# A change to a kernel

A Trainium2 kernel in raw Bass for eight cores. Each change is traced through the code before it is run; then its result is given, and at the end why.

## The inputs

From the reference program:

~~~python
kernel_name = 'mk_decoder_preln_d2_seqx_r8_5d44d4'
~~~

The reference program's inputs, by name, type and shape, before any split over the cores:

~~~text
x: float32 [128, 64, 128]
ctx_1024: float32 [128, 64, 128]
L0_attn_Wq: float32 [128, 128]
L0_attn_Wk: float32 [128, 128]
L0_attn_Wv: float32 [128, 128]
L0_attn_Wo: float32 [128, 128]
L0_xattn_igate_w: float32 [8, 384]
L0_xattn_igate_b: float32 [8]
L0_xattn_fgate_w: float32 [8, 384]
L0_xattn_fgate_b: float32 [8]
L0_xattn_ln_scale: float32 [128]
L0_ffn_gate_w: float32 [8, 128]
L0_ffn_W1: float32 [8, 192, 128]
L0_ffn_W2: float32 [8, 128, 96]
L0_ffn_Ws1: float32 [384, 128]
L0_ffn_Ws2: float32 [128, 192]
L1_attn_ln_gamma: float32 [128]
L1_attn_ln_beta: float32 [128]
L1_attn_Wq: float32 [128, 128]
L1_attn_bq: float32 [128]
L1_attn_Wk: float32 [128, 128]
L1_attn_bk: float32 [128]
L1_attn_Wv: float32 [128, 128]
L1_attn_bv: float32 [128]
L1_attn_Wo: float32 [128, 128]
L1_attn_bo: float32 [128]
L1_xattn_Wq: float32 [128, 128]
L1_xattn_bq: float32 [128]
L1_xattn_Wk: float32 [128, 128]
L1_xattn_bk: float32 [128]
L1_xattn_Wv: float32 [128, 128]
L1_xattn_bv: float32 [128]
L1_xattn_Wo: float32 [128, 128]
L1_xattn_bo: float32 [128]
L1_ffn_wg1: float32 [128, 32]
L1_ffn_bg1: float32 [32]
L1_ffn_wg2: float32 [32, 40]
L1_ffn_bg2: float32 [40]
L1_ffn_We: float32 [20, 128, 128]
L1_ffn_be: float32 [20, 128]
~~~

## The kernel

This version passes the check below. Parts that the changes do not touch are left out, as marked.

~~~python
import concourse.bass as bass
from concourse import mybir
from contextlib import ExitStack
fp32 = mybir.dt.float32
bf16 = mybir.dt.bfloat16
ALU = mybir.AluOpType
ACT = mybir.ActivationFunctionType
AX = mybir.AxisListType
CORES = 8
P = 128
SEQ = 64
BPT = P // SEQ
D = 128
LN_EPS = 1e-5
TG = 2
NB = TG * BPT
TOK = TG * P
def only(n, count):
    return (n,) if 0 <= n < count else ()
class Stage:
    pass
class Bank:
    def __init__(self, ap):
        self.ap, self.left = ap, None
    def claim(self, pe):
        if self.left:
            pe.wait_ge(*self.left)
class Idle:
    def __init__(self, g):
        self.zeros, self.set = g.sb("idle_zeros", [P, P], bf16), g.sem("idle_set")
    def setup_pool(self, pool):
        pool.memset(self.zeros[:, :], 0.0).then_inc(self.set, 1)
    def work(self, pe, bank, count):
        bank.claim(pe)
        for _ in range(count):
            pe.matmul(bank.ap, self.zeros[:, :], self.zeros[:, :].unsqueeze(1).to_broadcast([P, 4, P]), start=True, stop=True)
class Tables:
    EXP_LN, SILU, GELU = "natural_log_exp_and_others", "silu_and_others", "gelu_and_others"
    def __init__(self):
        self.now = None
    def use(self, act, name):
        if self.now != name:
            act.preload_act_table_set(name)
        self.now = name
class LayerNorm:
    def __init__(self, g, name, tiles, by_pool=(), twice=False):
        self.eps, self.tables, self.by_pool, self.twice = g.ln_eps, g.tables, by_pool, twice
        self.roots_of = 2 if twice else 1
        if by_pool:
            self.v, self.halves = (g.sb(f"{name}_{k}", [P, self.roots_of, TG]) for k in ("shifted", "halves"))
            self.halves_set = g.sem(name + "_halves_set")
        self.st = g.sb(name + "_st", [P, tiles, 6])
        self.mv = g.sb(name + "_mv", [P, tiles, 2])
        self.log = g.sb(name + "_log", [P, self.roots_of, tiles])
        self.rstd = g.sb(name + "_rstd", [P, self.roots_of, tiles])
        self.step, self.root_step = g.sem(name + "_step"), g.sem(name + "_root_step")
        self.seen = self.rooted = 0
    def setup_pool(self, pool):
        if self.by_pool:
            pool.memset(self.halves[:, :, :], -0.5).then_inc(self.halves_set, 1)
    def statistics(self, dve, tiles):
        for n, rows in tiles:
            dve.bn_stats(self.st[:, n, :], rows).then_inc(self.step, 1)
        for k, (n, rows) in enumerate(tiles):
            dve.wait_ge(self.step, 2 * TG * self.seen + k + 1)
            dve.bn_aggr(self.mv[:, n, :], self.st[:, n, :]).then_inc(self.step, 1)
        self.seen += 1
    def roots(self, act, first):
        q = slice(first, first + TG)
        while self.rooted in self.by_pool:
            self.rooted += 1
        self.tables.use(act, Tables.EXP_LN)
        act.wait_ge(self.step, 2 * TG * (self.rooted + 1))
        act.activation(self.log[:, 0, q], self.mv[:, q, 1], ACT.Ln, bias=self.eps[:, 0:1]).then_inc(self.root_step, 1)
        if self.twice:
            act.activation(self.log[:, 1, q], self.mv[:, q, 1], ACT.Ln, bias=self.eps[:, 1:2], scale=1.0 + LN_EPS).then_inc(self.root_step, 1)
        act.wait_ge(self.root_step, self.steps_before(self.rooted) + self.roots_of)
        act.activation(self.rstd[:, :, q], self.log[:, :, q], ACT.Exp, scale=-0.5).then_inc(self.root_step, 1)
        self.rooted += 1
    def powers(self, pool, first, call):
        q = slice(first, first + TG)
        v = self.v
        step = self.steps_before(call)
        pool.wait_ge(self.step, 2 * TG * (call + 1))
        pool.tensor_scalar(v[:, 0, :], self.mv[:, q, 1], LN_EPS, None, ALU.add).then_inc(self.root_step, 1)
        if self.twice:
            pool.tensor_scalar(v[:, 1, :], self.mv[:, q, 1], 1.0 + LN_EPS, LN_EPS * LN_EPS, ALU.mult, ALU.add).then_inc(self.root_step, 1)
        pool.wait_ge(self.halves_set, 1)
        pool.wait_ge(self.root_step, step + self.roots_of)
        pool.tensor_tensor(self.rstd[:, :, q], v[:, :, :], self.halves[:, :, :], ALU.pow).then_inc(self.root_step, 1)
    def steps_before(self, call):
        return (self.roots_of + 1) * call
    def wait_roots(self, dve, j):
        dve.wait_ge(self.root_step, self.steps_before(j + 1))
    def mean(self, n):
        return self.mv[:, n, 0:1]
    def scale(self, n):
        return self.rstd[:, 0, n:n + 1]
def group_rows(g, j):
    return [(n, g.x[:, n, :]) for n in range(TG * j, TG * j + TG)]
def linear_attention(g):
    HD = 8
    NH = D // HD
    KVW = D + NH
    EVERY = 2
    NORM, PROJECT, ROPE, SUMS, OUT, WEIGH, FINAL, ADD = 1, 2, 3, 4, 5, 6, 7, 8
    N = g.tiles // TG
    BY_DVE = 2
# ... lines 109 to 120 left out
    at = g.sb("la_at", [P, TG, D])
    atT = g.sb("la_atT", [D, TOK])
    qkv_b, kv_b, o_b, y_b = g.main[0:TG], g.main[2:2 + TG], g.main[4], g.main[5]
    xnT_b, qT_b = g.front
# ... lines 125 to 134 left out
    s.x_ready = lambda j: (x_new, j + 1)
    s.added = lambda j: EVERY * j + ADD
    def group(t, lag):
        return only((t - lag) // EVERY, N) if (t - lag) % EVERY == 0 else ()
    def setup_pool(pool):
        pool.memset(vo[:, :, :, :], 0.0).then_inc(ones_set, 1)
        pool.wait_ge(ones_set, 1)
        for b in range(BPT):
            pool.memset(vo[SEQ * b:SEQ * b + SEQ, :, b, D:KVW], 1.0).then_inc(ones_set, 1)
        pool.wait_ge(ones_set, 1 + BPT)
    def normalise(engine, t, groups):
        for j in group(t, NORM):
            if j in groups:
                ln.wait_roots(engine, j)
                if j >= 1:
                    engine.wait_ge(xnT_ready, j)
                for k in range(TG):
                    engine.tensor_scalar(xn[:, k, :], g.x[:, TG * j + k, :], ln.mean(TG * j + k), ln.scale(TG * j + k),
                                         ALU.subtract, ALU.mult).then_inc(xn_done, 1)
    def pe(pe, t):
        for j in group(t, PROJECT):
            pe.wait_ge(xnT_done, j + 1)
            for k in range(TG):
                qkv_b[k].claim(pe)
                mm = pe.matmul(qkv_ps[:, k, :], xnT[:, P * k:P * k + P], wqkv[:, :], start=True, stop=True)
                qkv_b[k].left = (v_done, BPT * (j + 1))
            mm.then_inc(qkv_done, 1)
        for j in group(t, SUMS):
            pe.wait_ge(qk_done, j + 1)
            qT_b.claim(pe)
            for k in range(TG):
                mm = pe.transpose(qT_ps[:, P * k:P * k + P], qk[:, k, 0:D], g.ident[:, :])
            mm.then_inc(qT_ready, 1)
            qT_b.left = (qT_done, j + 1)
            pe.wait_ge(v_done, BPT * (j + 1))
            if j == 0:
                pe.wait_ge(ones_set, 1 + BPT)
            for k in range(TG):
                kv_b[k].claim(pe)
                mm = pe.matmul(kv_ps[:, k, :, :], qk[:, k, D:2 * D], vo[:, k, :, :], start=True, stop=True)
                kv_b[k].left = (kvm_done, j + 1)
            mm.then_inc(kv_sum, 1)
        for j in group(t, FINAL):
            pe.wait_ge(atT_done, j + 1)
            if j == 0:
                pe.wait_ge(g.early, 16 * g.EARLY)
            y_b.claim(pe)
            for k in range(TG):
                mm = pe.matmul(y_ps[:, D * k:D * k + D], atT[:, P * k:P * k + P], wo[:, :], start=True, stop=True)
            mm.then_inc(y_done, 1)
            y_b.left = (x_new, j + 1)
        for j in group(t, NORM):
            pe.wait_ge(xn_done, TG * j + TG)
            xnT_b.claim(pe)
            for k in range(TG):
                mm = pe.transpose(xnT_ps[:, P * k:P * k + P], xn[:, k, :], g.ident[:, :])
            mm.then_inc(xnT_ready, 1)
            xnT_b.left = (xnT_done, j + 1)
        for j in group(t, OUT):
            pe.wait_ge(qT_done, j + 1)
            pe.wait_ge(kvm_done, j + 1)
            o_b.claim(pe)
            for k in range(TG):
                for h in range(BPT):
                    r = slice(SEQ * h, SEQ * h + SEQ)
                    mm = pe.matmul(o_ps[r, k, :], qT[:, P * k + SEQ * h:P * k + SEQ * h + SEQ], kvm[:, k, h, :], start=True, stop=True)
            mm.then_inc(o_done, 1)
            o_b.left = (at_done, j + 1)
        for j in group(t, WEIGH):
            pe.wait_ge(at_done, j + 1)
            y_b.claim(pe)
            for k in range(TG):
                mm = pe.transpose(y_ps[:, P * k:P * k + P], at[:, k, :], g.ident[:, :])
            mm.then_inc(atT_ready, 1)
            y_b.left = (atT_done, j + 1)
    def act(act, t):
        for j in group(t, FINAL):
# ... lines 212 to 234 left out
        for j in group(t, ROPE):
            act.wait_ge(ones_set, 1 + BPT)
            act.wait_ge(rope_ab, 2 * j + 2)
            if j >= 1:
# ... lines 239 to 242 left out
    def pool(pool, t):
        normalise(pool, t, range(BY_DVE, N))
        for j in group(t, ROPE):
            pool.wait_ge(rope_ab, 2 * j + 2)
            av = ra[:, :, :].rearrange("p t (n two) -> p (t n) two", two=2)
            bv = rb[:, :, :].rearrange("p t (n two) -> p (t n) two", two=2)
            pool.tensor_tensor(av, av, bv[:, :, ::-1], ALU.add).then_inc(rope_sum, 1)
# ... lines 250 to 286 left out
def mlstm(g, x_ready):
    N, ROWS = g.tiles // TG, g.tiles * BPT
    NH, HD = 8, 16
    HP = NH // 2
    VW = HD + 1
    BANKS = 4
    IDLE = 2
    STEPS = dict(stats=9, roots=8, k_turn=8, norm=7, k_copy=7, q_turn=6, q_copy=5, gates=4, masks=4, logs=3, scans=2, args=1,
                 floor_turn=1, floor_exp=0, values=0)
    FIRST_STEPS = {**STEPS, **dict(stats=6, roots=6, k_turn=7, norm=5, k_copy=6, q_turn=5, q_copy=4)}
    SECOND_STEPS = {**STEPS, **dict(stats=8)}
    EXP, WEIGH, VALUES = 1, 2, 3
    LAST = NB + VALUES
# ... lines 300 to 320 left out
    row_b, out_b = g.main[0:BANKS], g.main[4:6]
    f0, f1 = g.front
# ... lines 323 to 333 left out
    VB_SET = 1 + 4
    s.x_ready = lambda j: (x_new, j + 1)
    s.prep = FIRST_STEPS["stats"]
    by_row = lambda m: m.rearrange("p (b t) -> p b t", b=NB)
    def prepared(t, step):
        steps = lambda j: FIRST_STEPS if j == 0 else SECOND_STEPS if j == 1 else STEPS
        return [j for j in range(N) if t == NB * j - steps(j)[step]]
    def setup_pool(pool):
        ln_h.setup_pool(pool)
        pool.memset(vB[:, :, :, :, :, :], 0.0).then_inc(vB_set, 1)
        pool.wait_ge(vB_set, 1)
        for u in range(2):
            for h2 in range(2):
                pool.memset(vB[SEQ * h2:SEQ * h2 + SEQ, u, :, :, h2, HD:VW], 1.0).then_inc(vB_set, 1)
        pool.wait_ge(vB_set, VB_SET)
# ... lines 349 to 435 left out
            ln.roots(act, TG * j)
        for j in only((t - LAST - 1) // NB, N - 1) if (t - LAST - 1) % NB == 0 else ():
            ln_h.roots(act, 0)
    def pe(pe, t):
        for r in only(t, ROWS):
            j, u, b, bank = r // NB, r // NB % 2, r % NB, row_b[r % BANKS]
            if b == 0:
                pe.wait_ge(qG_done, HP * j + HP)
                pe.wait_ge(kE_done, 2 * j + 2)
                pe.wait_ge(argL_done, 2 * j + 2)
                pe.wait_ge(argR_done, HP * j + HP)
            g.idle.work(pe, bank, IDLE)
            pe.matmul(s_ps[r % BANKS], kE[:, u, b, :, :], qG[:, u, :, SEQ * b:SEQ * b + SEQ], start=True, stop=True)
            pe.matmul(e_ps[r % BANKS], argL[:, u, b, :, :], argR[:, u, b, :, :], start=True, stop=False)
            pe.matmul(e_ps[r % BANKS], g.ident16[:, :], causal[:, :].unsqueeze(1).to_broadcast([P, HP, SEQ]),
                      start=False, stop=True).then_inc(scores_ready, 1)
            bank.left = (c_done, r + 1)
        for r in only(t - VALUES, ROWS):
            j, u, b, n = r // NB, r // NB % 2, r % NB, r // BPT
            q = slice(SEQ * (r % BPT), SEQ * (r % BPT) + SEQ)
            pe.wait_ge(c_done, r + 1)
            if b == 0:
                pe.wait_ge(vB_done, 2 * j + 2)
            if r % BPT == 0:
                out_b[n % 2].claim(pe)
            for hp in range(HP):
                mm = pe.matmul(out_ps[n % 2][q, 2 * VW * hp:2 * VW * hp + 2 * VW], cT[:, r % BANKS, hp, :],
                               vB[:, u, b, hp, :, :], start=True, stop=True)
            mm.then_inc(pv_done, 1)
            out_b[n % 2].left = (h_done, 2 * j + 2)
        for j in prepared(t, "floor_turn"):
            pe.wait_ge(gate_step, j * 6 + 6)
            f0.claim(pe)
            for k in range(TG):
                mm = pe.transpose(fl_ps[:, k, :], floor[:, P * k:P * k + P], g.ident[0:NH, 0:NH])
            mm.then_inc(fl_ready, 1)
            f0.left = (fl_done, j + 1)
        for j in prepared(t, "gates"):
            if j == 0:
                pe.wait_ge(casts_done, 2)
                pe.wait_ge(g.mid, 16)
            pe.wait_ge(qT_done, j + 1)
            pe.wait_ge(kT_done, j + 1)
            f0.claim(pe)
            pe.matmul(gate_ps[0:40, :], wg[:, 0, :], qT[:, :], start=True, stop=False)
            pe.matmul(gate_ps[0:40, :], wgc[:, :], kT[:, :], start=False, stop=True).then_inc(gates_ready, 1)
            f0.left = (gate_step, j * 6 + 4)
        for j in prepared(t, "q_turn"):
            pe.wait_ge(q_done, TG * j + TG)
            f1.claim(pe)
            for k in range(TG):
                mm = pe.transpose(qT_ps[:, P * k:P * k + P], q_tok[:, k, :], g.ident[:, :])
            mm.then_inc(qT_in_ps, 1)
            f1.left = (qT_done, j + 1)
        for j in prepared(t, "k_turn"):
            if j == 0:
                pe.wait_ge(g.ctx_in, 16 * g.CTX_LOADS)
            f1.claim(pe)
            for k in range(NB):
                mm = pe.transpose(kT_ps[:, SEQ * k:SEQ * k + SEQ], g.ctx_rows[0:SEQ, NB * j + k, :], g.ident[0:SEQ, 0:SEQ])
            mm.then_inc(kT_in_ps, 1)
            f1.left = (kT_done, j + 1)
# ... lines 498 to 513 left out
    def dve(dve, t):
# ... lines 515 to 534 left out
        for j in prepared(t, "stats"):
            dve.wait_ge(*x_ready(j))
            ln.statistics(dve, group_rows(g, j))
            if j == 0:
# ... lines 539 to 566 left out
            if j >= 1:
                dve.wait_ge(fl_ready, j)
            dve.wait_ge(gate_step, j * 6 + 5)
            dve.tensor_tensor(floor[:, :], cs[:, :], cm[:, :], ALU.add).then_inc(gate_step, 1)
    s.pe, s.act, s.pool, s.dve, s.setup_pool = pe, act, pool, dve, setup_pool
    return s
def router(g, name, hidden, x_ready):
    if hidden:
        ROOTS, NORM, TURN, COPY, HIDDEN, GELU, LOGITS, BEST, EXP, SECOND, WEIGHTS = 0, 1, 1, 2, 2, 3, 3, 4, 4, 5, 6
    else:
        ROOTS, NORM, TURN, COPY, LOGITS, BEST, EXP, SECOND, WEIGHTS = 1, 2, 3, 4, 5, 6, 7, 7, 8
    N, EVERY = g.tiles // TG, 4
    BG = 1
    BT, BTOK = BG * TG, BG * TOK
    POOL_NORMS = 0 if hidden else N
    E = 20 if hidden else 8
    F = 32
    s = Stage()
    ln = LayerNorm(g, name + "_ln", g.tiles, by_pool=() if hidden else [N - 1])
    wgate, first = g.c[name + "_gate"], g.c[name + "_first"]
    if hidden:
# ... lines 588 to 599 left out
    f0, f1 = g.front
    tr_ps = f0.ap[:, 0:TOK]
    h_b, lg_b = (f0, f0) if hidden else (None, f1)
# ... lines 603 to 611 left out
    def group(t, lag):
        return only((t - lag) // EVERY, N) if (t - lag) % EVERY == 0 else ()
    def block(t, lag):
        return [j // BG for j in group(t, lag) if j % BG == BG - 1]
    def normalise(engine, t, groups):
        for j in group(t, NORM):
            if j in groups:
                ln.wait_roots(engine, j)
                if j >= 1:
                    engine.wait_ge(tr_ready, j)
                for k in range(TG):
                    n = TG * j + k
                    engine.tensor_scalar(xn[:, k, :], g.x[:, n, :], ln.mean(n), ln.scale(n),
                                         ALU.subtract, ALU.mult).then_inc(xn_done, 1)
    def pe(pe, t):
        for j in group(t, TURN):
            pe.wait_ge(xn_done, TG * j + TG)
            f0.claim(pe)
            for k in range(TG):
                mm = pe.transpose(tr_ps[:, P * k:P * k + P], xn[:, k, :], g.ident[:, :])
            mm.then_inc(tr_ready, 1)
            f0.left = (xT_done, j + 1)
        if hidden:
            for b in block(t, HIDDEN):
                if b == 0:
                    pe.wait_ge(g.last, 16)
                pe.wait_ge(*s.xT_ready(BG * b + BG - 1))
                h_b.claim(pe)
                pe.matmul(h_b.ap[0:F, 0:BTOK], wg1, xT[:, BTOK * b:BTOK * b + BTOK], start=True, stop=True).then_inc(h_ready, 1)
                h_b.left = (h_done, b + 1)
        for b in block(t, LOGITS):
            if hidden:
                pe.wait_ge(h_done, b + 1)
            else:
                if b == 0:
                    pe.wait_ge(g.mid, 16)
                pe.wait_ge(*s.xT_ready(BG * b + BG - 1))
            lg_b.claim(pe)
            for k in range(BT):
                mm = pe.matmul(lg_ps[:, k, :], hT[:, P * k:P * k + P] if hidden else xT[:, BTOK * b + P * k:BTOK * b + P * k + P],
                               wgate, start=True, stop=True)
            mm.then_inc(lg_ready, 1)
            lg_b.left = (lg_done, b + 1)
    def act_first(act, t):
        for j in group(t, COPY):
            act.wait_ge(tr_ready, j + 1)
            act.activation(xT[:, TOK * j:TOK * j + TOK], tr_ps, ACT.Copy).then_inc(xT_done, 1)
# ... lines 659 to 673 left out
    def pool(pool, t):
        normalise(pool, t, range(POOL_NORMS))
        for j in group(t, ROOTS):
            if j in ln.by_pool:
                ln.powers(pool, TG * j, j)
    def then(dve, op):
        steps[0] += 1
        op.then_inc(top_step, 1)
        dve.wait_ge(top_step, steps[0])
    def dve_first(dve, t):
        for b in block(t, WEIGHTS):
            dve.wait_ge(ex_done, b + 1)
            then(dve, dve.tensor_reduce(den[:, :], ex[:, :, :], AX.X, ALU.add))
            then(dve, dve.reciprocal(den[:, :], den[:, :]))
            then(dve, dve.tensor_tensor(pick[:, 0, :, :], pick[:, 0, :, :], ex[:, :, :], ALU.mult))
            dve.tensor_tensor(rw[:, BT * b:BT * b + BT, 0:E], pick[:, 0, :, :], over_experts(den[:, :]),
                              ALU.mult).then_inc(rw_done, 1)
            dve.wait_ge(rw_done, b + 1)
    def dve(dve, t):
        def best(k, src):
            then(dve, dve.tensor_tensor(eq[:, :, :], src[:, :, :], over_experts(top[:, k, :]), ALU.is_equal))
            then(dve, dve.tensor_tensor_scan(flat(pre[:, :, :]), flat(first), flat(eq[:, :, :]), 0.0, ALU.mult, ALU.add))
            then(dve, dve.scalar_tensor_tensor(out=pick[:, k, :, :], in0=pre[:, :, :], scalar=1.0, in1=eq[:, :, :],
                                          op0=ALU.is_equal, op1=ALU.mult))
        normalise(dve, t, range(POOL_NORMS, N))
        for j in group(t, 0):
            dve.wait_ge(*x_ready(j))
            ln.statistics(dve, group_rows(g, j))
        for b in block(t, BEST):
# ... lines 703 to 720 left out
def silu_experts(g, router, x_ready):
    N, E, UNITS = g.tiles // TG, 8, 8
    SILU, HIDDEN, WEIGHT, WEIGH, DOWN, HB = 1, 2, 3, 4, 5, 4
    OUT = UNITS + DOWN
    PARTS = [slice(32 * k, 32 * k + E + 1) for k in range(3)]
    PARTS_END = PARTS[2].stop
    CASTS = (-24, -22, -20)
    UP = 3
# ... lines 729 to 738 left out
    up_b, b_b, out_b = g.main[0:UP], g.main[3:5], g.main[5]
    f0 = g.front[0]
# ... lines 741 to 747 left out
    s.x_ready = lambda j: (x_new, j + 1)
    ALL = N * UNITS
    def setup_pool(pool):
        pool.memset(rw[:, :, :], 0.0).then_inc(cleared, 1)
        pool.memset(sel[:, :, :], 0.0).then_inc(cleared, 1)
        pool.wait_ge(cleared, 2)
        pool.memset(rw9[:, :, E:E + 1], 1.0).then_inc(cleared, 1)
        pool.wait_ge(cleared, 3)
    def group(t, lag):
        return only((t - lag) // UNITS, N) if (t - lag) % UNITS == 0 else ()
# ... lines 758 to 782 left out
    def pe(pe, t):
        for n in only(t, ALL):
            k, unit = n // UNITS, n % UNITS
            bank = up_b[n % UP]
            if n == 0:
                pe.wait_ge(g.late, 16)
            if unit == 0:
                pe.wait_ge(*router.xT_ready(k))
            bank.claim(pe)
            for half in range(2):
                mm = pe.matmul(bank.ap[:, TOK * half:TOK * half + TOK], w1[:, half, unit, :], xT[:, TOK * k:TOK * k + TOK],
                               start=True, stop=True)
            mm.then_inc(up_ready, 1)
            bank.left = (hid_done, n + 1)
        for k in group(t, 0):
            pe.wait_ge(*router.rw_ready(k))
            if k == 0:
                pe.wait_ge(cleared, 3)
            f0.claim(pe)
            for q in range(TG):
                mm = pe.transpose(rw_ps[:, P * q:P * q + P], rw9[:, TG * k + q, :], g.ident[:, :])
            mm.then_inc(rwT_ready, 1)
            f0.left = (rw_part, k * 4 + 2)
        for n in only(t - WEIGHT, ALL):
            k, unit = n // UNITS, n % UNITS
            bank = b_b[n % 2]
            if n == 0:
                pe.wait_ge(casts_done, 3)
            if unit == 0:
                pe.wait_ge(rw_part, k * 4 + 4)
            bank.claim(pe)
            pe.matmul(bank.ap[:, 0:TOK], sel[:, unit, :], rw[:, k % 2, :], start=True, stop=True).then_inc(b_ready, 1)
            bank.left = (hw_done, n + 1)
        for n in only(t - DOWN, ALL):
            k, unit = n // UNITS, n % UNITS
            pe.wait_ge(hw_done, n + 1)
            if unit == 0:
                out_b.claim(pe)
            mm = pe.matmul(out_ps, w2[:, unit, :], hw[:, n % 2, :], start=(unit == 0), stop=(unit == UNITS - 1))
            mm.then_inc(part_done, 1)
            if unit == UNITS - 1:
                out_b.left = (yT_done, k + 1)
        for k in group(t, OUT):
            pe.wait_ge(yT_done, k + 1)
            turn_b(k).claim(pe)
            for q in range(TG):
                mm = pe.transpose(turn_b(k).ap[:, P * q:P * q + P], yT[:, P * q:P * q + P], g.ident[:, :])
            mm.then_inc(y_ready, 1)
            turn_b(k).left = (x_new, k + 1)
# ... lines 832 to 855 left out
def softmax_attentions(g, x_ready):
    G, M, HD = 4, 4, 8
    H, W = G * M, M * SEQ
    HB, VW = H // 2, HD + 1
    OWN = g.tiles // TG
    GROUPS, PAIRS, PPG = 2 * OWN, 2 * g.tiles, TG
    GH = G // 2
    HALF = GH * W
    PREP, PAUSE = 8, 3
    MAX, EXP, TURN, VALUES = 1, 2, 3, 5
    WEIGH, FINAL, ADD = 9, 10, 11
    SCALE = 1.0 / HD ** 0.5
# ... lines 868 to 874 left out
    W_ = {n: {k: g.c[f"{n}_{k}"] for k in ("wqk", "wv", "wo", "bo", "cols")} for n in ("sa", "xa")}
# ... lines 876 to 888 left out
    VBS = 3
# ... lines 890 to 894 left out
    at = g.sb("at_at", [P, TG, D])
    atT = g.sb("at_atT", [D, TOK])
    s_b, pT_b, at_b = g.main[0:4], g.main[4], g.main[5]
    f0, f1 = g.front
# ... lines 899 to 910 left out
    SET = 3
    s.x_ready = lambda j: (x_new, OWN + j + 1)
    before = lambda j: x_ready(j) if causal(j) else (x_new, j - OWN + 1)
    by_row = lambda m: m.rearrange("p (b s) -> p b s", b=NB)
    local = lambda j: j % OWN
    def halves(t, lag):
        return (half_at[t - lag],) if t - lag in half_at else ()
    def group(t, lag):
        return (starts.index(t - lag),) if t - lag in starts else ()
    own = lambda t, lag: [j for j in group(t, lag) if causal(j)]
    other = lambda t, lag: [j for j in group(t, lag) if not causal(j)]
    def measured(t):
        return [j for j in group(t, -PREP) if j not in ln.by_pool] + [j for j in group(t, -PREP - 1) if j in ln.by_pool]
    def q_k_done(j):
        return (rope_done, 2 * j + 2) if causal(j) else (qk_out, 2 * j + 2)
    def setup_pool(pool):
        ln.setup_pool(pool)
        pool.memset(vB[:, :, :, :, :], 0.0).then_inc(setup_done, 1)
        pool.wait_ge(setup_done, 1)
        for half in range(2):
            ones = vB[SEQ * half:SEQ * half + SEQ, :, :, :, VW * half + HD:VW * half + VW]
            pool.memset(ones, 1.0).then_inc(setup_done, 1)
        pool.wait_ge(setup_done, SET)
# ... lines 934 to 968 left out
    def act(act, t):
# ... lines 970 to 987 left out
        for k, half in halves(t, TURN):
            act.wait_ge(pT_ready, 2 * k + half + 1)
            if k >= 2:
                act.wait_ge(pv_done, 2 * (k - 2) + half + 1)
            act.activation(pT[:, k % 2, half, :], pT_b.ap, ACT.Copy).then_inc(pT_done, 1)
        for j in group(t, -5):
            act.wait_ge(aT_ready, j + 1)
            if j >= 1:
                act.wait_ge(v_ready, j)
            if causal(j):
                cols = W_["sa"]["cols"]
                act.activation(acT[:, 0, :], f0.ap[:, 0:TOK], ACT.Identity, bias=cols[:, 6:7], scale=cols[:, 5:6]).then_inc(aT_done, 1)
            else:
                act.activation(acT[:, :, :], f0.ap.rearrange("p (k n) -> p k n", k=2), ACT.Copy).then_inc(aT_done, 1)
        for j in own(t, -1) + other(t, -2):
            act.wait_ge(*q_k_done(j))
# ... lines 1004 to 1013 left out
    def pe(pe, t):
        if t == -PREP - 1:
            pe.wait_ge(casts_done, 3)
            f1.claim(pe)
            for k, n in enumerate(("sa", "xa")):
                mm = pe.matmul(f1.ap[:, D * k:D * k + D], bvb[:, k, :], W_[n]["wo"], start=True, stop=True)
            mm.then_inc(bias_ready, 1)
            f1.left = (ybias_done, 2)
        for k, half in halves(t, TURN):
            pe.wait_ge(exp_done, 2 * k + half + 1)
            pT_b.claim(pe)
            for c in range(4):
                gr, pr = GH * half + c // 2, c % 2
                mm = pe.transpose(pT_b.ap[:, P * c:P * c + P], prob[:, k % 2, gr, P * pr:P * pr + P], g.ident[:, :])
            mm.then_inc(pT_ready, 1)
            pT_b.left = (pT_done, 2 * k + half + 1)
        for k, half in halves(t, 0):
            j = k // PPG
            u = j % 2
            if k % PPG == 0 and half == 0:
                pe.wait_ge(km_done, j + 1)
                pe.wait_ge(mask_done, M // 2 * (j + 1))
            for gr in range(GH * half, GH * half + GH):
                s_b[gr].claim(pe)
                if causal(j):
                    pe.matmul(s_b[gr].ap[:, 0:W], g.ident16[:, :], cm[:, :].unsqueeze(1).to_broadcast([P, M, SEQ]),
                              start=True, stop=False, skip_group_check=True)
            for gr in range(GH * half, GH * half + GH):
                f = slice(M * HD * gr, M * HD * gr + M * HD)
                for i in range(BPT):
                    b = k % PPG * BPT + i
                    mm = pe.matmul(s_b[gr].ap[SEQ * i:SEQ * i + SEQ, 0:W], ra[f, u, 0, SEQ * b:SEQ * b + SEQ], km[f, u, b, :, :],
                                   start=not causal(j), stop=True, tile_position=(M * HD * gr, SEQ * i), skip_group_check=True)
            mm.then_inc(s_ready, 1)
            for gr in range(GH * half, GH * half + GH):
                s_b[gr].left = (sub_done, 2 * k + half + 1)
        for j in group(t, -6):
            pe.wait_ge(an_done, TG * j + TG)
            f0.claim(pe)
            for k in range(TG):
                mm = pe.transpose(f0.ap[:, P * k:P * k + P], an[:, k, :], g.ident[:, :])
            if not causal(j):
                if j == OWN:
                    pe.wait_ge(g.tokens_in, 16)
                for k in range(TG):
                    mm = pe.transpose(f0.ap[:, TOK + P * k:TOK + P * k + P], g.ctx_tokens[:, TG * local(j) + k, :], g.ident[:, :])
            mm.then_inc(aT_ready, 1)
            f0.left = (aT_done, j + 1)
        for j in own(t, -1) + other(t, -4):
            bank = f1 if causal(j) else f0
            pe.wait_ge(aT_done, j + 1)
            bank.claim(pe)
# ... lines 1066 to 1070 left out
        for j in group(t, -4):
# ... lines 1072 to 1074 left out
            pe.matmul(f1.ap[:, 0:TOK], wqk[n][:, 0, :], acT[:, 0, :], start=True, stop=True)
            pe.matmul(f1.ap[:, TOK:2 * TOK], wqk[n][:, 1, :], acT[:, 0 if causal(j) else 1, :], start=True, stop=True).then_inc(qk_ready, 1)
            f1.left = (qk_out, 2 * j + 2)
            if causal(j):
# ... lines 1079 to 1083 left out
        for k, half in halves(t, VALUES):
# ... lines 1085 to 1089 left out
            for c in range(HB // 2):
                n = HB // 2 * half + c
                for i in range(BPT):
                    q = slice(SEQ * i, SEQ * i + SEQ)
                    mm = pe.matmul(o_ps[q, k % PPG, 2 * VW * n:2 * VW * n + 2 * VW], pT[:, k % 2, half, P * c + SEQ * i:P * c + SEQ * i + SEQ],
                                   vB[:, j % VBS, k % PPG * BPT + i, n, :], start=True, stop=True, tile_position=(0, SEQ * i))
            mm.then_inc(pv_done, 1)
            at_b.left = (at_done, j + 1)
        for j in group(t, WEIGH):
            pe.wait_ge(at_done, j + 1)
            f1.claim(pe)
            for k in range(TG):
                mm = pe.transpose(y_ps[:, P * k:P * k + P], at[:, k, :], g.ident[:, :])
            mm.then_inc(at_turned, 1)
            f1.left = (atT_done, j + 1)
        for j in group(t, FINAL):
            pe.wait_ge(atT_done, j + 1)
            f1.claim(pe)
            for k in range(TG):
                mm = pe.matmul(y_ps[:, D * k:D * k + D], atT[:, P * k:P * k + P], W_[name(j)]["wo"], start=True, stop=True)
            mm.then_inc(y_ready, 1)
            f1.left = (x_new, j + 1)
    def rotate(dve, j, part):
        bank, dst, ready, done = ((f1, ra[:, j % 2], qk_ready, qk_out), (f0, rb, qk2_ready, rb_done))[part]
        dve.wait_ge(ready, j + 1)
        if part == 0 and j >= 2:
            dve.wait_ge(s_ready, 2 * PPG * (j - 1))
        if part == 1 and j >= 1:
            dve.wait_ge(rope_done, 2 * j)
        for k in range(2):
            c = 2 * part + k
            dve.scalar_tensor_tensor(out=by_row(dst[:, k, :]), in0=by_row(bank.ap[:, TOK * k:TOK * k + TOK]),
                                     scalar=W_["sa"]["cols"][:, c:c + 1], in1=rope[:, part, :].unsqueeze(1).to_broadcast([D, NB, SEQ]),
                                     op0=ALU.add, op1=ALU.mult).then_inc(done, 1)
    def dve(dve, t):
# ... lines 1125 to 1129 left out
        if t == -PREP:
            dve.wait_ge(bias_ready, 1)
            for k, n in enumerate(("sa", "xa")):
                dve.tensor_tensor(ybias[:, k, :], f1.ap[:, D * k:D * k + D], W_[n]["bo"], ALU.add).then_inc(ybias_done, 1)
        for j in group(t, ADD):
            rows = g.x[:, TG * local(j):TG * local(j) + TG, :]
# ... lines 1136 to 1183 left out
def linear_experts(g, router, out_tokens):
    E, C = 20, 4
    CH = E // C
    BY_ACT, BY_DVE = (1, 3), (0, 2, 4)
    N = g.tiles
    EARLY = 3
    PAIR, BIAS, FOLD, ADD = 3, 5, 5, 6
    HURRIED, LAST = N - 2, N - 1
# ... lines 1192 to 1202 left out
    def tile(t, lag=0):
        return only((t - lag) // 2, N) if (t - lag) % 2 == 0 else ()
    def group(t, lag):
        return only((t - lag) // (2 * TG), N // TG) if (t - lag) % (2 * TG) == 0 else ()
    def products(t):
        return [(n, c) for n in tile(t) for c in range(EARLY)] + [(n, c) for n in tile(t, 1) for c in range(EARLY, CH)]
    def sync(sp):
        for j in range(N // TG):
            sp.wait_ge(x_new, TG * j + TG)
            sp.dma_start(out_tokens[:, TG * j:TG * j + TG, :], g.x[:, TG * j:TG * j + TG, :]).then_inc(g.stored, 16)
        sp.wait_ge(g.stored, 16 * (N // TG))
    def act(act, t):
# ... lines 1215 to 1217 left out
        for n, c in products(t - 1):
            if c in BY_ACT:
                if n % TG == 0:
                    act.wait_ge(*router.rw_ready(n // TG))
                act.wait_ge(e_ready, n * CH + c + 1)
                if c == BY_ACT[0] and n >= 2:
# ... lines 1224 to 1228 left out
    def pe(pe, t):
        for n, c in products(t):
            bank = e_b(n, c)
            if n == 0:
                pe.wait_ge(g.last, 16)
            if n % TG == 0 and c == 0:
                pe.wait_ge(*router.xT_ready(n // TG))
            bank.claim(pe)
            pe.matmul(bank.ap, xT[:, P * n:P * n + P], we[:, c, :], start=True, stop=True).then_inc(e_ready, 1)
            bank.left = (act_prod, n * 2 + BY_ACT.index(c) + 1) if c in BY_ACT else (dve_prod, n * 3 + BY_DVE.index(c) + 1)
        for j in group(t, 2):
            pe.wait_ge(*router.rw_ready(j))
            rwT_b.claim(pe)
            for q in range(TG):
                mm = pe.transpose(rwT_b.ap[0:E, P * q:P * q + P], rw[:, TG * j + q, :], g.ident[:, :])
            mm.then_inc(rwT_ready, 1)
            rwT_b.left = (rwT_done, j + 1)
        for n in tile(t, BIAS):
            pe.wait_ge(rwT_done, n // TG + 1)
            b_b.claim(pe)
            pe.matmul(b_b.ap[:, 0:D], rwT[:, n // TG, P * (n % TG):P * (n % TG) + P], be, start=True, stop=True).then_inc(b_ready, 1)
            b_b.left = (part_done, n + 1)
    def pool(pool, t):
        for n in tile(t, PAIR):
# ... lines 1253 to 1268 left out
            for c, ready, count in ((3, act_prod, n * 2 + 2), (4, dve_prod, n * 3 + 3)):
                pool.wait_ge(acc_done, n * 4 + c - 1)
                pool.wait_ge(ready, count)
                pool.tensor_tensor(sum_, sum_, p[:, c, :], ALU.add).then_inc(acc_done, 1)
    def dve(dve, t):
# ... lines 1274 to 1282 left out
        for n, c in products(t - 1):
            if c in BY_DVE:
                if n % TG == 0:
                    dve.wait_ge(*router.rw_ready(n // TG))
                if c == BY_DVE[0] and n >= 2:
                    dve.wait_ge(acc_done, (n - 1) * 4)
# ... lines 1289 to 1316 left out
PACKS = {
# ... lines 1318 to 1326 left out
    at = 0
# ... lines 1328 to 1339 left out
def decoder_kernel(nc, w, shapes, x_tokens, ctx_tokens, ctx_rows, out_tokens, tiles):
    g = Stage()
    with ExitStack() as held:
        g.tiles = tiles
        g.sb = lambda name, shape, dt=fp32: held.enter_context(nc.sbuf_tensor(name, shape, dt))
        g.sem = lambda name: held.enter_context(nc.semaphore(name))
# ... lines 1346 to 1349 left out
        g.rw = {"r0": g.sb("r0_rw", [P, tiles, 9])}
        g.xT = {"r0": g.sb("r0_xT", [D, tiles * P])}
# ... lines 1352 to 1357 left out
        psum = held.enter_context(nc.psum_tensor("psum", [P, 8, 512], fp32))
        banks = [Bank(psum[:, k, :]) for k in range(8)]
        g.main_all, g.main, g.front = psum, banks[0:6], banks[6:8]
        g.x_in = [g.sem(f"x_in{j}") for j in range(tiles // TG)]
        g.first, g.early, g.mid, g.late, g.last = (g.sem(n + "_in") for n in PACKS)
# ... lines 1363 to 1365 left out
        g.args_in, g.ARG_LOADS = g.sem("args_in"), 2
        g.stored = g.sem("stored")
        ident16_done = g.sem("ident16_done")
        g.tables = Tables()
        g.idle = Idle(g)
        g.ln_eps, g.eps_set = g.sb("ln_eps", [P, 2]), g.sem("eps_set")
        r0 = router(g, "r0", False, lambda j: ml.x_ready(j))
        se = silu_experts(g, r0, lambda j: ml.x_ready(j))
        at = softmax_attentions(g, se.x_ready)
        whole = g.sb
        with ExitStack() as shared:
            g.sb = lambda name, shape, dt=fp32: shared.enter_context(nc.sbuf_tensor(name, shape, dt))
            g.argL = g.sb("ml_argL", [40, 2, NB, 2, SEQ])
            g.argR = g.sb("ml_argR", [40, 2, NB, 4, SEQ])
            la = linear_attention(g)
            ml = mlstm(g, la.x_ready)
        g.sb = whole
        g.rw["r1"] = g.sb("r1_rw", [P, tiles, 20])
        g.xT["r1"] = g.sb("r1_xT", [D, tiles * P])
        r1 = router(g, "r1", True, at.x_ready)
        le = linear_experts(g, r1, out_tokens)
        start, at_tick = {}, 0
        start[la] = 0
        start[ml] = start[la] + la.added(0) + ml.prep
        start[r0] = start[ml] + 9
        start[se] = start[ml] + 18
        start[at] = start[se] + 34
        start[r1] = start[at] + at.added(0)
        start[le] = start[at] + at.ticks
        order = [la, ml, r0, se, at, r1, le]
        late_order = [la, ml, r0, se, at, le, r1]
        ticks = range(-1, start[le] + 2 * tiles + 6)
        with nc.Block() as blk:
            @blk.sync
            def _(sp):
                for j in range(tiles // TG):
                    sp.dma_start(g.x[:, TG * j:TG * j + TG, :], x_tokens[:, TG * j:TG * j + TG, :]).then_inc(g.x_in[j], 16)
                sp.dma_start(packs["mid"][:, :], w["mid"]).then_inc(g.mid, 16)
                sp.dma_start(g.ctx_rows[:, :, :], ctx_rows).then_inc(g.ctx_in, 16)
                sp.dma_start(g.argL[:, :, :, :, :], w["argL"]).then_inc(g.args_in, 16)
                sp.dma_start(g.argR[:, :, :, :, :], w["argR"]).then_inc(g.args_in, 16)
                sp.dma_start(packs["late"][:, :], w["late"]).then_inc(g.late, 16)
                sp.dma_start(g.ctx_tokens[:, :, :], ctx_tokens).then_inc(g.tokens_in, 16)
                sp.dma_start(packs["last"][:, :], w["last"]).then_inc(g.last, 16)
                le.sync(sp)
            @blk.scalar
            def _(act):
                act.dma_start(packs["first"][:, :], w["first"]).then_inc(g.first, 16)
                act.dma_start(packs["early"][:, :], w["early"]).then_inc(g.early, 16)
                for t in ticks:
                    r1.act_first(act, t - start[r1])
                    for s in late_order:
                        if s is r0:
                            s.act_first(act, t - start[s])
                        s.act(act, t - start[s])
            @blk.tensor
            def _(pe):
                pe.wait_ge(g.idle.set, 1)
                pe.wait_ge(g.first, 16)
                pe.wait_ge(ident16_done, 1)
                for t in ticks:
                    for s in late_order:
                        s.pe(pe, t - start[s])
            @blk.gpsimd
            def _(pool):
                g.idle.setup_pool(pool)
                pool.memset(g.ln_eps[:, 0:1], LN_EPS).then_inc(g.eps_set, 1)
                pool.memset(g.ln_eps[:, 1:2], LN_EPS * LN_EPS).then_inc(g.eps_set, 1)
                for s in (la, ml, r0, se, at):
                    s.setup_pool(pool)
                for t in ticks:
                    for s in order:
                        s.pool(pool, t - start[s])
            @blk.vector
            def _(dve):
                dve.wait_ge(g.first, 16)
                dve.tensor_copy(g.ident16[:, :], g.ident).then_inc(ident16_done, 1)
                for t in ticks:
                    for s in late_order:
                        if s is le:
                            r1.dve_first(dve, t - start[r1])
                        s.dve(dve, t - start[s])
                        if s is r0:
                            s.dve_first(dve, t - start[s])
def shape_constants():
# ... lines 1451 to 1458 left out
    c["rope_c"] = np.tile(np.repeat(cos, 2, axis=1), (2, 32))
    s = np.stack([sin, -sin], axis=-1).reshape(64, 8)
    c["rope_s"] = np.tile(s, (2, 32))
# ... lines 1462 to 1468 left out
    c["ml_keep"] = np.tile(1.0 - first, (8, 1))
    c["ml_restart"] = np.tile(-1e30 * first, (8, 1))
# ... lines 1471 to 1473 left out
    c["ml_causal"] = np.tile(np.where(t <= s, 0.0, -1e30), (2, 1))
# ... lines 1475 to 1482 left out
    c["at_rope"] = np.stack([np.tile(np.repeat(cos.T, 2, axis=0), (16, 1)),
                             np.tile(np.stack([-sin.T, sin.T], axis=1).reshape(8, 64), (16, 1))], axis=1)
    c["at_causal"] = np.tile(np.where(s <= t, 0.0, -1e30), (2, 1))
    return {k: np.ascontiguousarray(v, dtype=np.float32) for k, v in c.items()}
def laid_out(inputs):
# ... lines 1488 to 1501 left out
    c["ml_scale"] = np.tile(i["L0_xattn_ln_scale"], (128, 1))
# ... lines 1503 to 1515 left out
    for name, src, extra in (("sa", "L1_attn", True), ("xa", "L1_xattn", False)):
# ... lines 1517 to 1521 left out
        c[name + "_bo"] = np.tile(i[src + "_bo"], (128, 1))
# ... lines 1523 to 1531 left out
    c["r1_bg2"] = np.tile(i["L1_ffn_bg2"][0:20], (128, 1))
    return {k: np.ascontiguousarray(v) for k, v in c.items()}
def packed(arrays, keys):
    import numpy as np
    flat = [arrays[k].reshape(arrays[k].shape[0], -1) for k in keys]
    return np.concatenate([np.pad(a, ((0, 128 - a.shape[0]), (0, 0))) for a in flat], axis=1)
def kernel(**inputs):
# ... lines 1539 to 1548 left out
    rows_twice = lambda m: _np.ascontiguousarray(_np.tile(m.transpose(1, 0, 2), (BPT, 1, 1)))
# ... lines 1550 to 1553 left out
    aps = {k: nc.dram_tensor(f"in_{k}", v.shape, _mybir.dt.from_np(v.dtype), kind="ExternalInput").ap()
           for k, v in per_core[0].items()}
    out = nc.dram_tensor("out", per_core[0]["x"].shape, _mybir.dt.float32, kind="ExternalOutput").ap()
# ... lines 1557 to 1561 left out
~~~

## The check

Each version is built for the chip and then run in the instruction-level simulator with its race detector on. The run must end, and the outputs must be finite and agree with the reference within bounds. A version can fail by a data race, a semaphore race, a deadlock, NaN or inf, wrong values, a read of memory that it has not written, or a refusal by the build. The simulator fills memory that was never written with NaN and refuses most reads of bytes that still belong to an earlier tile. The race detector takes semaphore waits and drains, with what follows from them, as order. Queue order serves between TensorE's matmuls and transposes, except in the row-tile case below; on another engine it does not order a compute instruction's write after an earlier compute instruction's read, whatever the distance. It also counts as data races, when nothing orders them, two engines on one PSUM bank and 32-partition quadrant, reads included; two matmuls from different row tiles of one tiling mode into one bank and quadrant; and two Pool instructions in which different Q7 cores both read or both write the same 16 partitions, the cores being counted from each operand's start partition. A wait on an engine's compute instruction covers its earlier compute instructions. Most reads of SBUF or PSUM bytes last written under another tensor's name are refused, padding included.

## Change 1, to the kernel above

~~~diff
--- before.py
+++ after.py
@@ -15,6 +15,7 @@
 TG = 2
 NB = TG * BPT
 TOK = TG * P
+WARM_START = 16
 def only(n, count):
     return (n,) if 0 <= n < count else ()
 class Stage:
@@ -31,7 +32,8 @@
     def setup_pool(self, pool):
         pool.memset(self.zeros[:, :], 0.0).then_inc(self.set, 1)
     def work(self, pe, bank, count):
-        bank.claim(pe)
+        if count:
+            bank.claim(pe)
         for _ in range(count):
             pe.matmul(bank.ap, self.zeros[:, :], self.zeros[:, :].unsqueeze(1).to_broadcast([P, 4, P]), start=True, stop=True)
 class Tables:
@@ -153,6 +155,8 @@
                                          ALU.subtract, ALU.mult).then_inc(xn_done, 1)
     def pe(pe, t):
         for j in group(t, PROJECT):
+            if j == 1:
+                g.idle.work(pe, qkv_b[0], 6)
             pe.wait_ge(xnT_done, j + 1)
             for k in range(TG):
                 qkv_b[k].claim(pe)
@@ -160,6 +164,7 @@
                 qkv_b[k].left = (v_done, BPT * (j + 1))
             mm.then_inc(qkv_done, 1)
         for j in group(t, SUMS):
+            g.idle.work(pe, qT_b, 4 if j == N - 1 else 0)
             pe.wait_ge(qk_done, j + 1)
             qT_b.claim(pe)
             for k in range(TG):
@@ -175,6 +180,7 @@
                 kv_b[k].left = (kvm_done, j + 1)
             mm.then_inc(kv_sum, 1)
         for j in group(t, FINAL):
+            g.idle.work(pe, y_b, 2)
             pe.wait_ge(atT_done, j + 1)
             if j == 0:
                 pe.wait_ge(g.early, 16 * g.EARLY)
@@ -191,6 +197,7 @@
             mm.then_inc(xnT_ready, 1)
             xnT_b.left = (xnT_done, j + 1)
         for j in group(t, OUT):
+            g.idle.work(pe, o_b, 2)
             pe.wait_ge(qT_done, j + 1)
             pe.wait_ge(kvm_done, j + 1)
             o_b.claim(pe)
@@ -201,6 +208,7 @@
             mm.then_inc(o_done, 1)
             o_b.left = (at_done, j + 1)
         for j in group(t, WEIGH):
+            g.idle.work(pe, y_b, 4 if j == N - 1 else 0)
             pe.wait_ge(at_done, j + 1)
             y_b.claim(pe)
             for k in range(TG):
@@ -439,6 +447,8 @@
     def pe(pe, t):
         for r in only(t, ROWS):
             j, u, b, bank = r // NB, r // NB % 2, r % NB, row_b[r % BANKS]
+            if r == 0:
+                g.idle.work(pe, bank, 8)
             if b == 0:
                 pe.wait_ge(qG_done, HP * j + HP)
                 pe.wait_ge(kE_done, 2 * j + 2)
@@ -453,17 +463,18 @@
         for r in only(t - VALUES, ROWS):
             j, u, b, n = r // NB, r // NB % 2, r % NB, r // BPT
             q = slice(SEQ * (r % BPT), SEQ * (r % BPT) + SEQ)
+            if r % BPT == 0:
+                g.idle.work(pe, out_b[n % 2], 3 if r >= ROWS - BPT else 0)
             pe.wait_ge(c_done, r + 1)
             if b == 0:
                 pe.wait_ge(vB_done, 2 * j + 2)
-            if r % BPT == 0:
-                out_b[n % 2].claim(pe)
             for hp in range(HP):
                 mm = pe.matmul(out_ps[n % 2][q, 2 * VW * hp:2 * VW * hp + 2 * VW], cT[:, r % BANKS, hp, :],
                                vB[:, u, b, hp, :, :], start=True, stop=True)
             mm.then_inc(pv_done, 1)
             out_b[n % 2].left = (h_done, 2 * j + 2)
         for j in prepared(t, "floor_turn"):
+            g.idle.work(pe, f0, 6 if j == 0 else 0)
             pe.wait_ge(gate_step, j * 6 + 6)
             f0.claim(pe)
             for k in range(TG):
@@ -570,7 +581,7 @@
             dve.tensor_tensor(floor[:, :], cs[:, :], cm[:, :], ALU.add).then_inc(gate_step, 1)
     s.pe, s.act, s.pool, s.dve, s.setup_pool = pe, act, pool, dve, setup_pool
     return s
-def router(g, name, hidden, x_ready):
+def router(g, name, hidden, x_ready, warm):
     if hidden:
         ROOTS, NORM, TURN, COPY, HIDDEN, GELU, LOGITS, BEST, EXP, SECOND, WEIGHTS = 0, 1, 1, 2, 2, 3, 3, 4, 4, 5, 6
     else:
@@ -625,6 +636,7 @@
                                          ALU.subtract, ALU.mult).then_inc(xn_done, 1)
     def pe(pe, t):
         for j in group(t, TURN):
+            g.idle.work(pe, f0, warm[j])
             pe.wait_ge(xn_done, TG * j + TG)
             f0.claim(pe)
             for k in range(TG):
@@ -643,6 +655,7 @@
             if hidden:
                 pe.wait_ge(h_done, b + 1)
             else:
+                g.idle.work(pe, lg_b, 4 if b >= 2 else 0)
                 if b == 0:
                     pe.wait_ge(g.mid, 16)
                 pe.wait_ge(*s.xT_ready(BG * b + BG - 1))
@@ -809,6 +822,7 @@
             if n == 0:
                 pe.wait_ge(casts_done, 3)
             if unit == 0:
+                g.idle.work(pe, bank, 5 if k == N - 1 else 0)
                 pe.wait_ge(rw_part, k * 4 + 4)
             bank.claim(pe)
             pe.matmul(bank.ap[:, 0:TOK], sel[:, unit, :], rw[:, k % 2, :], start=True, stop=True).then_inc(b_ready, 1)
@@ -1020,8 +1034,8 @@
             mm.then_inc(bias_ready, 1)
             f1.left = (ybias_done, 2)
         for k, half in halves(t, TURN):
+            g.idle.work(pe, pT_b, 1)
             pe.wait_ge(exp_done, 2 * k + half + 1)
-            pT_b.claim(pe)
             for c in range(4):
                 gr, pr = GH * half + c // 2, c % 2
                 mm = pe.transpose(pT_b.ap[:, P * c:P * c + P], prob[:, k % 2, gr, P * pr:P * pr + P], g.ident[:, :])
@@ -1031,6 +1045,7 @@
             j = k // PPG
             u = j % 2
             if k % PPG == 0 and half == 0:
+                g.idle.work(pe, s_b[0], 3 if j < 3 else 0)
                 pe.wait_ge(km_done, j + 1)
                 pe.wait_ge(mask_done, M // 2 * (j + 1))
             for gr in range(GH * half, GH * half + GH):
@@ -1048,8 +1063,8 @@
             for gr in range(GH * half, GH * half + GH):
                 s_b[gr].left = (sub_done, 2 * k + half + 1)
         for j in group(t, -6):
+            g.idle.work(pe, f0, 4 if j < 3 else 0)
             pe.wait_ge(an_done, TG * j + TG)
-            f0.claim(pe)
             for k in range(TG):
                 mm = pe.transpose(f0.ap[:, P * k:P * k + P], an[:, k, :], g.ident[:, :])
             if not causal(j):
@@ -1096,6 +1111,7 @@
             mm.then_inc(pv_done, 1)
             at_b.left = (at_done, j + 1)
         for j in group(t, WEIGH):
+            g.idle.work(pe, f1, 5 if j == GROUPS - 1 else 0)
             pe.wait_ge(at_done, j + 1)
             f1.claim(pe)
             for k in range(TG):
@@ -1232,6 +1248,7 @@
             if n == 0:
                 pe.wait_ge(g.last, 16)
             if n % TG == 0 and c == 0:
+                g.idle.work(pe, bank, 8 if n == N - TG else 0)
                 pe.wait_ge(*router.xT_ready(n // TG))
             bank.claim(pe)
             pe.matmul(bank.ap, xT[:, P * n:P * n + P], we[:, c, :], start=True, stop=True).then_inc(e_ready, 1)
@@ -1369,7 +1386,7 @@
         g.tables = Tables()
         g.idle = Idle(g)
         g.ln_eps, g.eps_set = g.sb("ln_eps", [P, 2]), g.sem("eps_set")
-        r0 = router(g, "r0", False, lambda j: ml.x_ready(j))
+        r0 = router(g, "r0", False, lambda j: ml.x_ready(j), warm=(0, 0, 4, 4))
         se = silu_experts(g, r0, lambda j: ml.x_ready(j))
         at = softmax_attentions(g, se.x_ready)
         whole = g.sb
@@ -1382,7 +1399,7 @@
         g.sb = whole
         g.rw["r1"] = g.sb("r1_rw", [P, tiles, 20])
         g.xT["r1"] = g.sb("r1_xT", [D, tiles * P])
-        r1 = router(g, "r1", True, at.x_ready)
+        r1 = router(g, "r1", True, at.x_ready, warm=(0, 2, 2, 9))
         le = linear_experts(g, r1, out_tokens)
         start, at_tick = {}, 0
         start[la] = 0
@@ -1421,6 +1438,7 @@
             @blk.tensor
             def _(pe):
                 pe.wait_ge(g.idle.set, 1)
+                g.idle.work(pe, g.front[1], WARM_START)
                 pe.wait_ge(g.first, 16)
                 pe.wait_ge(ident16_done, 1)
                 for t in ticks:
~~~

### Trace

1. The hunks, in order.
- `WARM_START = 16`: a constant.
- `Idle.work`: `bank.claim(pe)` now sits under `if count:`.
- linear_attention pe: idle matmuls on main[0] at PROJECT j=1, on f1 at SUMS, on main[5] at FINAL and WEIGH, and on main[4] at OUT.
- mlstm pe: 8 idle matmuls on row_b[0] at r=0. VALUES gets `work(out_b[n % 2], 3 or 0)` and loses its own claim. floor_turn gets idle on f0.
- router: new argument `warm`; idle on f0 in TURN and on lg_b in LOGITS when not hidden.
- silu_experts: idle on b_b.
- softmax_attentions: TURN gets idle on pT_b (count 1) and loses its claim. s_b[0] gets idle. The block at lag -6 gets `work(f0, 4 or 0)` and loses its claim. WEIGH gets idle on f1.
- linear_experts: idle on the product bank.
- Callers pass `warm`. An idle burst of WARM_START on front[1] starts the PE queue.

2. Is an idle matmul legal on these banks? It writes `bank.ap`, which is `psum[:, k, :]`, [P, 512] fp32. That is exactly one 2 KiB bank, the largest output the Trainium skill's PSUM page allows. The moving operand is `[P, 4, P]` = 512 columns of bf16 zeros, and start and stop are both set. It holds for every new bank.

3. WARM_START. Are the zeros written first? `pe.wait_ge(g.idle.set, 1)` stands before the burst, and `g.idle.setup_pool(pool)` is the first Pool work. `left` of f1 is None, and `claim` tests `if self.left`. Nobody has read bank 7 yet. Later PE writes to f1 follow in the PE queue, where matmuls complete in program order. Settled.

4. linear_attention. At PROJECT j=1, `work` claims qkv_b[0] with `left = (v_done, 2)`. This is the same wait the loop meets a moment later, only ahead of `wait_ge(xnT_done, 2)`. Two waits in one queue with no PE instruction that others need between them cannot make a cycle. For FINAL at j=0: WEIGH at t=6 left y_b at (atT_done, 1), and FINAL at t=7 claims that before the idle writes. For OUT at j=1, o_b carries (at_done, 1). SUMS and WEIGH with count 0 skip the claim inside `work`, but `qT_b.claim(pe)` and `y_b.claim(pe)` remain below. These six lines do no harm.

5. Rows of mlstm. At r=0, `work(pe, bank, 8)` claims row_b[0], and the later `g.idle.work(pe, bank, IDLE)` has IDLE=2, so it still claims for every row. floor_turn keeps `f0.claim(pe)`, and its idle at j=0 stands behind a claim of its own.

6. VALUES of mlstm. The removed lines were:
`if r % BPT == 0: out_b[n % 2].claim(pe)`.
The replacement is `g.idle.work(pe, out_b[n % 2], 3 if r >= ROWS - BPT else 0)`. With BPT=2, r % 2 == 0 and r >= ROWS-2 select one row only, r = ROWS-2. For every other even r the count is 0, `if count:` is false, and no wait is issued. Does another wait cover the reuse of the bank?
Take r=0..3: n=0,0,1,1, and banks main[4] and main[5] are written. Each sets `left = (h_done, 2)`, the release by the reader of group 0. At r=4: j=1, b=0, n=2, out_b[0] = main[4] again. The old code waited `h_done >= 2` here; the new code has only `c_done >= 5` and `vB_done >= 4`.

7. Could c_done or vB_done carry that order? Row r runs scores at t=r, and weighing at t=r+2 (`WEIGH = 2`), so c of row 4 belongs to t=6. Its value matmuls are at t=7 (`VALUES = 3`). Row 3, the last of group 0, issues its value matmuls at t=6 and only then raises pv_done to 4. The read that gives h of group 0 needs that, and `LAST = NB + VALUES` = 7 places the group's end at t=7. So c of row 4 and vB of group 1 (`values=0`, t=4) belong to ticks before that read. Even on the rule that a wait covers an engine's earlier instructions, c_done >= 5 reaches back only to tick 6. The dve and act lines of mlstm are partly left out, so the exact position of the h read is not printed; the tick constants and the old `left` tuple are what place it.

8. Do other PE waits between row 3 and row 4 help? At t=7 the row block handles r=7, b=3. Its idle claim of row_b[3] waits c_done >= 4, which is older. la precedes ml in `late_order`. Start of ml is 0 + 8 + 6 = 14, so la, whose last ADD with four groups is at tick 14, has nothing left at tick 21. `prepared` blocks come after the value matmuls. Nothing printed waits for h_done.
So PE writes main[4] at r=4 while the vector-side readers of main[4] for group 0 may be running. That is a write after an unordered read, and also two engines on one PSUM bank and quadrant, which the Trainium skill's PSUM page calls a collision.

9. Middle trip r=8: n=4, main[4], old wait h_done >= 4, now none. Last trip r=ROWS-2: count 3, the claim is there. The fault repeats at every group but shows first at r=4.

10. softmax_attentions. TURN has count 1 always, so pT_b is still claimed, ahead of the exp_done wait, which is harmless. Lag -6: j<3 claims; for j>=3 the count is 0 and `f0.claim(pe)` is gone, so the transposes enter f0 after `an_done` alone. The previous user of f0 may be the projection at lag -1/-4 or a router. Whether an_done covers that reader rests on partly omitted lines, so this is a second, possible race of the same kind, later in time. The s_b[0] and WEIGH additions keep later claims.

11. Routers and experts. TURN and LOGITS keep `f0.claim` and `lg_b.claim`. `warm` has four entries for j=0..3, which fits N=4; the value of `tiles` is not printed. b_b and the product bank keep `bank.claim(pe)` after idle. In each of these the idle burst writes only behind a claim.

12. Deadlock? The change removes waits or advances them past other waits of the same queue; no new wait names a count produced later in the PE queue. No operand becomes illegal.

13. Weighing: the lost claim on out_b is met first, at mlstm row 4, and the detector should report an unordered PE write against the read of main[4]. The lost f0 claim for j>=3 is second. Wrong values could follow, but the race is reported first. The remaining doubt is the hidden position of the h read. The forecast is a data race on PSUM.

Verdict before the run: it fails with a data race (chance of passing: 5 in 100).

### Result

The version failed with a data race.

~~~text
PsumBankConflict: PSUM bank conflict (core 0): DVE READ(psum) and the earlier PE WRITE(psum) both use PSUM bank 4, partitions 0-31, and nothing orders them: the earlier instruction is PE instruction #218 and engine DVE is only synchronized with PE instructions through #207.
Prior Instruction I-1311 :  PE Matmult out=[dt.float32@psum_set+2150:[[4096, 64], [1, 34]]] in=[dt.float32@ml_vB_set+646:[[1088, 128], [1, 34]], dt.float32@ml_cT_set+192:[[1024, 128], [1, 64]]] start_tensor_calc=True stop_tensor_calc=True tile_size=(128, 64) tile_position=(0, 0)  update:S[ml_pv_done]++1
Current Instruction I-3467 : DVE TensorScalarPtr wait:S[ml_fl_done]>=1 out=[dt.float32@ml_den_set:[[16, 128], [1, 16]]] in=[dt.float32@psum_set+2064:[[4096, 128], [512, 2], [17, 8]], -1, dt.float32@ml_fl_set:[[32, 128], [1, 16]]] op0=AluOpType.mult reverse0=False op1=AluOpType.max reverse1=False apply_transpose=False is_tensor_scalar_addr=False is_scalar_tensor_tensor=True is_tensor_tensor_scan=False negate_second_output=False  update:S[ml_den_step]++1
~~~

## Trying a fix

Steps 6 to 8 found it. PE #218 writes bank 4 at 2150 = 2048 + 102; vB offset 646 = 544 + 102 means u=1, b=0, hp=3, so r=4. The DVE read from 2064, ordered through #207, takes group 0's denominators. `if count:` caused it, in step 10's block too.

~~~diff
--- before.py
+++ after.py
@@ -33,6 +33,5 @@
         pool.memset(self.zeros[:, :], 0.0).then_inc(self.set, 1)
     def work(self, pe, bank, count):
-        if count:
-            bank.claim(pe)
+        bank.claim(pe)
         for _ in range(count):
             pe.matmul(bank.ap, self.zeros[:, :], self.zeros[:, :].unsqueeze(1).to_broadcast([P, 4, P]), start=True, stop=True)
~~~

Every `work` call claims again, so row 4 waits for h_done >= 2 before it writes bank 4, and the lag -6 block waits on f0 for j >= 3. The other count-0 calls wait only for what their later claim asks, with no PE instruction between, so no deadlock is added. No matmul, space or count changes. The remaining risk is a second fault among the idle bursts that the first race hid, or one resting on left-out lines. Chance of passing: 93 in 100.

The patched version passed the check.

The pass confirms that the claims lost through count 0 were enough to fail the check; the patched version was not run on a chip. It cures the fault by restoring the order that stood there before, with all idle bursts kept. It gives up the skipping of claims at count 0; outside VALUES and the lag -6 block, the restored claim only asks early for what a later claim asks. Claims put back in those two blocks, with `if count:` kept, should do too. No run isolates the f0 loss, which rests on left-out lines.

## Why change 1 failed

The rule that decides is in the check and in the Trainium skill's PSUM page: PE and DVE on one bank and quadrant need an order between them. Before change 1, `out_b[n % 2].claim(pe)` at every `r % BPT == 0` gave it, by the h_done wait left for the bank. The fault needs both edits: `if count:` skips the claim inside `work`, and VALUES lost its own claim. The words "in step 10's block too" in the fix say more than the run shows: the claim is lost there, but no race on f0 was reported.

A chip could be harmed too (not run): the page says simultaneous access raises PSUM_COLLISION, and row 4 may also overwrite columns still unread.

The trace in hindsight. The forecast was right. Steps 6 and 7 decided it, and they hold: count 0 drops the wait, and c_done and vB_done reach back only to ticks before the read. Recounted: the claim wants (h_done, 2) at r=4 and (h_done, 4) at r=8, the start of ml is 14, and the values of row 4 come at t=7. Step 7 placed the reader from tick constants because the DVE lines are left out; the message names a DVE read of group 0 in bank 4 with no order to row 4's write, though not its tick. Step 8 passes over the `prepared` blocks of t=6, which stand between the value matmuls of rows 3 and 4. With four groups only q_turn of group 3 falls there on PE, and it waits for q_done and for f1's kT_done, not for h_done, so the conclusion stands. The second fault of step 10, f0 for j>=3, stays unproved. The patched version does not have it, since `work` claims f0 at any count.

To carry over. When a bank claim is folded into a helper that skips it at count 0, evaluate the count for each trip of the loop, and where it is 0 look for another wait that covers the bank's last reader.
